# A change to a kernel

A Trainium2 kernel in Tile. Each change is traced through the code before it is run; then its result is given, and at the end why.

## The inputs

From the reference program:

~~~python
kernel_name = 'mk_seq_preln_d1_jaxref_r8_4fe468'
~~~

The reference program's inputs, by name, type and shape:

~~~text
L0_attn_x: float32 [4, 1024, 128]
L0_attn_ln_w: float32 [128]
L0_attn_ln_b: float32 [128]
L0_attn_f_W_in: float32 [512, 128]
L0_attn_f_W_conv: float32 [256, 4]
L0_attn_f_b_conv: float32 [256]
L0_attn_f_W_x: float32 [40, 256]
L0_attn_f_W_dt: float32 [256, 8]
L0_attn_f_b_dt: float32 [256]
L0_attn_f_A_log: float32 [256, 16]
L0_attn_f_D: float32 [256]
L0_attn_f_W_out: float32 [128, 256]
L0_attn_b_W_in: float32 [512, 128]
L0_attn_b_W_conv: float32 [256, 4]
L0_attn_b_b_conv: float32 [256]
L0_attn_b_W_x: float32 [40, 256]
L0_attn_b_W_dt: float32 [256, 8]
L0_attn_b_b_dt: float32 [256]
L0_attn_b_A_log: float32 [256, 16]
L0_attn_b_D: float32 [256]
L0_attn_b_W_out: float32 [128, 256]
L0_ffn_Wqkv: float32 [6, 128, 3072]
L0_ffn_q_scale: float32 [6, 64]
L0_ffn_k_scale: float32 [6, 64]
L0_ffn_Wo: float32 [6, 1024, 128]
L0_ffn_ln_g: float32 [6, 128]
L0_ffn_ln_b: float32 [6, 128]
L0_ffn_W1: float32 [6, 128, 682]
L0_ffn_b1: float32 [6, 682]
L0_ffn_W2: float32 [6, 341, 128]
L0_ffn_b2: float32 [6, 128]
~~~

## The kernel

This version passes the check below. Parts that the changes do not touch are left out, as marked.

~~~python
from functools import partial
from itertools import chain
import concourse.bass as bass
import concourse.tile as tile
from concourse import mybir
from concourse._compat import with_exitstack
from concourse.masks import make_identity
F32 = mybir.dt.float32
BF16 = mybir.dt.bfloat16
AF = mybir.ActivationFunctionType
ALU = mybir.AluOpType
AX = mybir.AxisListType
PSUM = bass.MemoryType.PSUM
DRAM = bass.MemoryType.DRAM
ET = mybir.EngineType
P = 128
B, T, D = 4, 1024, 128
NBLK = T // P
ALLB = B * NBLK
EPS = 1e-5
DI = 256
NC = DI // P
NS = 16
RANK = 8
NX = RANK + 2 * NS
KC = 4
TC = 512
NTC = T // TC
DG = 32
SG = P // DG
NSG = NS // SG
NDG = P // DG
DG8 = P // NS
NJ = DG // DG8
DEPTH = 6
H = 16
DH = 64
W = 32
NHP = H // 2
SB = 256
NSB = T // SB
FI = 341
FM = (128, 128, 85)
NEG = -1e30
LEAST = 1e-24
LIFT = 6.931471805599453
def bc(ap, axis, shape):
    return ap.unsqueeze(axis).to_broadcast(list(shape))
@with_exitstack
def make_consts(ctx, tc, pool, first):
    nc = tc.nc
    c = {}
    c["ident"] = pool.tile([P, P], F32, name="ident")
    make_identity(nc, c["ident"])
    if first:
        flip = c["flip"] = pool.tile([P, P], F32, name="flip")
# ... lines 57 to 61 left out
        ones = pool.tile([P, DG], F32, name="ones")
# ... lines 63 to 67 left out
        states = c["states"] = pool.tile([P, DG], F32, name="states")
# ... lines 69 to 72 left out
    else:
        flip = c["flip"] = pool.tile([P, P], F32, name="flip")
# ... lines 75 to 79 left out
        wide = c["states"] = pool.tile([P, 2 * DG - DG8], F32, name="wide")
# ... lines 81 to 85 left out
        ident16 = c["ident16"] = pool.tile([P, P], BF16, name="ident16")
        nc.vector.tensor_copy(ident16, c["ident"])
        mean = c["mean"] = pool.tile([P, P], F32, name="mean")
        nc.vector.memset(mean, 1.0 / D)
        center = c["center"] = pool.tile([P, P], F32, name="center")
        nc.vector.tensor_tensor(center, c["ident"], mean, ALU.subtract)
        tp = ctx.enter_context(tc.tile_pool(name="t_mask", bufs=1))
        m32 = tp.tile([P, 8, 2 * W], F32, name="m32")
# ... lines 94 to 104 left out
        mask = c["mask"] = pool.tile([P, 8, 2 * W], BF16, name="mask")
        nc.vector.tensor_copy(mask, m32)
        mask0 = c["mask0"] = pool.tile([P, 8, 2 * W], BF16, name="mask0")
# ... lines 108 to 112 left out
def norm_stats(nc, pool, src, n, eps, name):
    mv = pool.tile([P, n, 2], F32, name=f"mv_{name}")
    for i in range(n):
        st = pool.tile([P, 6], F32, name="bnst", bufs=4)
        nc.vector.bn_stats(st, src[:, i, :])
        nc.vector.bn_aggr(mv[:, i, :], st)
    rstd = pool.tile([P, n], F32, name=f"rstd_{name}")
    nc.scalar.activation(rstd, mv[:, :, 1], AF.Ln, bias=eps)
    nc.scalar.activation(rstd, rstd, AF.Exp, scale=-0.5)
    return mv, rstd
def normalize(nc, out, src, mv, rstd, n):
    nc.vector.scalar_tensor_tensor(mv[:, :, 0], mv[:, :, 0], -1.0, rstd, ALU.mult, ALU.mult)
    for i in range(n):
        nc.scalar.activation(
            out[:, i, :], src[:, i, :], AF.Identity, scale=rstd[:, i : i + 1], bias=mv[:, i, 0:1]
        )
# ... lines 129 to 132 left out
):
    nc = tc.nc
    nc.scalar.preload_act_table_set("natural_log_exp_and_others")
    cp = ctx.enter_context(tc.tile_pool(name="m_const", bufs=1))
    c = make_consts(tc, cp, True)
    ident, flip, states = c["ident"], c["flip"], c["states"]
    eps = cp.tile([P, 1], F32, name="m_eps")
    nc.vector.memset(eps, EPS)
    x_tiled = x.rearrange("(n p) d -> p n d", p=P)
    lnwb_sb = cp.tile([P, 2], F32, name="lnwb_sb")
    nc.scalar.dma_start(out=lnwb_sb, in_=lnwb)
    w = []
    for d in range(2):
        wd = {
            "wtap": cp.tile([P, KC, DI], F32, name=f"wtap{d}"),
            "wz": cp.tile([P, DI], F32, name=f"wz{d}"),
            "wx": cp.tile([P, NC, NX], F32, name=f"wx{d}"),
            "wdt": cp.tile([RANK, DI], F32, name=f"wdt{d}"),
            "wout": cp.tile([P, NC, D], F32, name=f"wout{d}"),
            "vec": cp.tile([P, NC, 3], F32, name=f"vec{d}"),
            "nega": cp.tile([P, NC, NDG, NSG], F32, name=f"nega{d}"),
# ... lines 154 to 171 left out
    sp = ctx.enter_context(tc.tile_pool(name="m_seq", bufs=1))
    wp = ctx.enter_context(tc.tile_pool(name="m_work", bufs=2))
    ps = ctx.enter_context(tc.tile_pool(name="m_ps", bufs=4, space=PSUM))
    psd = ctx.enter_context(tc.tile_pool(name="m_psd", bufs=2, space=PSUM))
    psy = ctx.enter_context(tc.tile_pool(name="m_psy", bufs=1, space=PSUM))
    def one(name):
        return ps.tile([P, TC], F32, name=name, tag="bank")
    seq = [None] * B
    def load(b):
        x1 = sp.tile([P, NBLK, D], F32, name="x1b" if b else "x1")
        xl = sp.tile([P, NBLK, D], F32, name="xl")
        s = slice(b * NBLK, (b + 1) * NBLK)
        nc.sync.dma_start(out=x1, in_=x_tiled[:, s, :])
        mv, rstd = norm_stats(nc, sp, x1, NBLK, eps, "x")
        normalize(nc, xl, x1, mv, rstd, NBLK)
        mv, rstd = norm_stats(nc, sp, xl, NBLK, eps, "l")
        nc.gpsimd.tensor_tensor(x1, x1, xl, ALU.add)
        normalize(nc, xl, xl, mv, rstd, NBLK)
        if b:
            nc.sync.dma_start(out=x1_dram[:, s, :], in_=x1)
        seq[b] = (x1, xl)
    def prepare(b, d, out):
# ... lines 194 to 200 left out
        xnT = sp.tile([P, KC - 1 + T], F32, name="xnT")
        nc.gpsimd.memset(xnT[:, 0 : KC - 1], 0.0)
        for t in range(NTC):
# ... lines 204 to 214 left out
            nc.vector.tensor_scalar(
                xnT[:, at : at + TC], pm, lnwb_sb[:, 0:1], lnwb_sb[:, 1:2], ALU.mult, ALU.add
            )
            yield
        pre = sp.tile([P, 2 * NC, T], F32, name="pre", bufs=2)
        for m in range(NC):
            for t, s in enumerate(halves):
                pm = one("pm")
                for k in range(KC):
# ... lines 224 to 227 left out
                    )
                nc.vector.tensor_scalar(pre[:, m, s], pm, vec[:, m, 0:1], None, ALU.add)
                yield
        for m in range(NC):
# ... lines 232 to 239 left out
        xc = pre[:, 0:NC] if b else sp.tile([P, NC, T], F32, name="xc", bufs=2)
        nc.scalar.activation(xc, pre[:, 0:NC], AF.Silu)
        nc.scalar.activation(pre[:, NC:], pre[:, NC:], AF.Silu)
        back = tc.keep_in_program_order(
            nc.scalar.preload_act_table_set("natural_log_exp_and_others")
        )
        gate = dram.tile([NC, P, T], F32, name=f"gate{b}{d}")
        bcd = dram.tile([NX, T], F32, name=f"bcd{b}{d}")
        dts = dram.tile([2, NC, P, T], F32, name=f"dts{b}{d}")
        out += [xc, gate, bcd, dts]
        nc.sync.dma_start(out=gate.rearrange("m p t -> p m t"), in_=pre[:, NC:])
        if b:
            xcs = dram.tile([NC, P, T], F32, name=f"xcs{b}{d}")
            nc.sync.dma_start(out=xcs.rearrange("m p t -> p m t"), in_=xc)
            spilled[b, d] = (xcs, gate, bcd, dts)
        yield
        xdbl = sp.tile([NX, T], F32, name="xdbl")
# ... lines 257 to 266 left out
        for m in range(NC):
            bdt = vec[:, m, 1:2]
            at = []
            for s in halves:
                pm, pv = one("pm"), one("pv")
                e = wp.tile([P, TC], F32, name="e")
                lg = wp.tile([P, TC], F32, name="lg")
# ... lines 274 to 276 left out
                )
                with tc.issue_after(back.ins):
                    nc.scalar.activation(e, pm, AF.Abs, bias=bdt)
                    nc.scalar.activation(pv, pm, AF.Relu, bias=bdt)
                    nc.scalar.activation(e, e, AF.Exp, scale=-1.0)
                    nc.scalar.activation(pm, e, AF.Identity, bias=1.0)
                    nc.scalar.activation(lg, e, AF.Ln, bias=1.0)
                at.append((pm, pv, e, lg))
                yield
            for pm, pv, e, lg in at:
                nc.vector.scalar_tensor_tensor(pm, pm, 1.0, e, ALU.subtract, ALU.subtract)
                nc.vector.tensor_tensor(lg, lg, pm, ALU.subtract)
                nc.vector.tensor_tensor(pv, pv, lg, ALU.add)
                yield
            for s, (pm, pv, e, lg) in zip(halves, at):
# ... lines 292 to 296 left out
    def rows(name, src, at):
        tile_ = sp.tile([P, T], F32, name=name, bufs=2)
        nc.sync.dma_start(
            out=tile_,
            in_=bc(src[at : at + SG, :], 0, [DG, SG, T]),
        )
        return tile_
    def spread(name, src):
        tile_ = sp.tile([P, T], F32, name=name, bufs=5)
        nc.sync.dma_start(
            out=tile_,
            in_=bc(src, 1, [DG, SG, T]),
        )
        return tile_
    def scan(d, ready, m, more):
        wd = w[d]
        xc, gate, bcd, dts = ready
        acc = psy.tile([P, T], F32, name="acc")
        szl = sp.tile([P, T], F32, name="szl")
        nc.sync.dma_start(out=szl, in_=gate[m])
        at = []
        for q in range(NDG):
            ch = slice(q * DG, (q + 1) * DG)
            at.append((spread("dtr", dts[0, m, ch, :]), spread("dtur", dts[1, m, ch, :])))
        for g in range(NSG):
            br, cr = rows("b", bcd, RANK + g * SG), rows("c", bcd, RANK + NS + g * SG)
            hs = []
            for q in range(NDG):
                dtr, dtur = at[q]
                h = wp.tile([P, T], F32, name="h", bufs=6)
                nc.gpsimd.tensor_tensor(h, dtur, br, ALU.mult)
                for t in range(NTC):
                    s = slice(t * TC, (t + 1) * TC)
                    da = psd.tile([P, TC], F32, name="da")
# ... lines 331 to 333 left out
                    nc.vector.tensor_tensor_scan(
                        h[:, s], da, h[:, s], h[:, t * TC - 1 : t * TC] if t else 0.0,
                        ALU.mult, ALU.add,
                    )
                nc.gpsimd.tensor_tensor(h, h, cr, ALU.mult)
                hs.append(h)
                for _ in range(3):
                    next(more, None)
# ... lines 342 to 348 left out
        y = xc[:, m, :]
        nc.vector.scalar_tensor_tensor(y, y, wd["vec"][:, m, 2:3], acc, ALU.mult, ALU.add)
        nc.gpsimd.tensor_tensor(y, y, szl, ALU.mult)
    def project(b, d, y):
        x1 = seq[b][0]
        for q in range(NTC):
            po = one("pm").rearrange("p (a c) -> p a c", c=D)
            for i in range(4):
                k = q * 4 + i
                for m in range(NC):
                    nc.tensor.matmul(
                        po[:, i, :], lhsT=y[:, m, k * P : (k + 1) * P],
                        rhs=w[d]["wout"][:, m, :], start=(m == 0), stop=(m == NC - 1),
                    )
            ks = slice(q * 4, q * 4 + 4)
            if d == 1:
                rev = wp.tile([P, 4, D], F32, name="rev", bufs=1)
                nc.scalar.copy(rev, po)
                po = one("pm").rearrange("p (a c) -> p a c", c=D)
                for i in range(4):
                    nc.tensor.matmul(
                        po[:, i, :], lhsT=flip, rhs=rev[:, 3 - i, :], start=True, stop=True
                    )
                ks = slice(NBLK - 4 - q * 4, NBLK - q * 4)
            nc.vector.scalar_tensor_tensor(x1[:, ks, :], po, 0.5, x1[:, ks, :], ALU.mult, ALU.add)
            yield
    def store(b):
# ... lines 376 to 387 left out
    def rotary(l):
        sc = sp.tile([P, 2, 2, DH], F32, name="rsc")
# ... lines 390 to 394 left out
        for q in range(2):
            tab = sp.tile([P, 4, 4 * DH], F32, name="rtab")
# ... lines 397 to 403 left out
    def fold(l):
        w1s = sp.tile([P, 2 * FI], F32, name="w1s")
        lv = sp.tile([P, 9], F32, name="lv")
        nc.sync.dma_start(out=lv, in_=lvec[l])
        nc.sync.dma_start(out=w1s, in_=w1[l])
        pb = one("pm")
        for g in range(2):
# ... lines 411 to 416 left out
        for g in range(2):
            for n, k in ((slice(3 * g, 3 * g + 2), P), (slice(3 * g + 2, 3 * g + 3), FM[2])):
                nc.vector.tensor_tensor(lv[:k, n], pb[:k, n], lv[:k, n], ALU.add)
        nc.scalar.activation(w1s, w1s, AF.Copy, scale=lv[:, 7:8])
        nc.sync.dma_start(out=w1f[l], in_=w1s)
        nc.sync.dma_start(out=lvf[l], in_=lv)
    units = [(b, d) for b in range(B) for d in range(2)]
    ready = [[] for _ in units]
    for _ in prepare(*units[0], ready[0]):
        pass
    def beside():
        for i in range(1, 4):
            yield from prepare(*units[i], ready[i])
        for l in range(DEPTH):
            yield from rotary(l)
            fold(l)
            yield
        for i in range(4, len(units)):
            yield from prepare(*units[i], ready[i])
    more = beside()
    for d in range(2):
        for m in range(NC):
            scan(d, ready[d], m, more)
        behind = project(0, d, ready[d][0])
        more = chain(behind, more) if d == 0 else chain(more, behind, store(0))
    for _ in more:
        pass
class Beside:
    def __init__(self, ctx, tc, c, one, eps, wout, vecs, alog8, x1_dram, xsa, spilled):
        nc = self.nc = tc.nc
        self.tc, self.c, self.one, self.eps = tc, c, one, eps
        self.x1_dram, self.xsa, self.spilled = x1_dram, xsa, spilled
        cp = ctx.enter_context(tc.tile_pool(name="b_const", bufs=1))
        self.sp = ctx.enter_context(tc.tile_pool(name="b_s", bufs=1))
        self.ps = ctx.enter_context(tc.tile_pool(name="b_ps", bufs=1, space=PSUM))
        self.w = []
        self.streams = 1
        for d in range(2):
            wo = cp.tile([P, NC, D], F32, name=f"b_wout{d}")
            vec = cp.tile([P, NC, 3], F32, name=f"b_vec{d}")
            na = cp.tile([P, NC * P // DG8], F32, name=f"b_nega{d}")
            nc.scalar.dma_start(out=wo, in_=wout[d].rearrange("(c p) k -> p c k", p=P))
            nc.scalar.dma_start(out=vec, in_=vecs[d].rearrange("(c p) k -> p c k", p=P))
            nc.scalar.dma_start(out=na, in_=alog8[d])
            nc.scalar.activation(na, na, AF.Exp)
            nc.vector.tensor_scalar(na, na, -1.0, None, ALU.mult)
            self.w.append((wo, vec, na))
    def start(self):
        self.units = [
            (b, d, t, m)
            for b in range(1, B) for d in range(2) for t in range(NTC) for m in range(NC)
        ]
        self.n = len(self.units) * NDG * NJ
        self.at = dict.fromkeys(("decay", "input", "scan", "output", "fetch", "add", "skip", "gate"), 0)
        self.unit, self.h, self.da, self.acc, self.tail = {}, {}, {}, {}, []
        self.want = "q"
        self.dt = {}, {}
        self.ready = 0
        self.fetched = 0
        self.parts = []
        self.fetch_unit()
        for part in self.parts:
            part()
        self.parts = []
        self.spread_rows(0)
        for n in range(3):
            self.steps(n)
    def next(self, name, n):
        if self.at[name] == n:
            return None
        self.at[name] += 1
        return self.at[name] - 1
    def place(self, n):
        k, u = divmod(n, NJ * NDG)
        j, q = divmod(u, NDG)
        return k, self.units[k], j, q
    def fetch_unit(self):
        k = self.fetched
        self.fetched += 1
        nc, sp = self.nc, self.sp
        b, d, t, m = self.units[k]
        xcs, gate, bcd, _ = self.spilled[b, d]
        s = slice(t * TC, (t + 1) * TC)
        if m == 0:
            self.y = sp.tile([P, NC, TC], F32, name="sy", bufs=2)
            br = sp.tile([P, TC], F32, name="sb", bufs=2)
            cr = sp.tile([P, TC], F32, name="sc", bufs=2)
            self.rows = br, cr
        sz = sp.tile([P, TC], F32, name="ssz", bufs=2)
        self.unit[k] = (self.y, *self.rows, sz)
        def of(name):
            if name in "bc":
                at = RANK if name == "b" else RANK + NS
                nc.sync.dma_start(
                    out=self.unit[k][1 if name == "b" else 2],
                    in_=bc(bcd[at : at + NS, s], 1, [NS, DG8, TC]),
                )
            elif name == "y":
                nc.sync.dma_start(out=self.unit[k][0][:, m, :], in_=xcs[m, :, s])
            else:
                nc.sync.dma_start(out=sz, in_=gate[m, :, s])
        self.parts += [partial(of, name) for name in ("bcyz" if m == 0 else "yz")]
    def spread_rows(self, k):
        self.pb = self.ps.tile([P, TC], F32, name="pb")
        self.nc.scalar.copy(self.pb, self.unit[k][1])
    def steps(self, n):
        _, (b, d, t, m), j, q = self.place(n)
        ch = q * DG + j * DG8
        for x in range(2):
            dt = self.dt[x][n] = self.sp.tile([P, TC], F32, name=f"sdt{x}", bufs=3)
            self.nc.sync.dma_start(
                out=dt,
                in_=bc(
                    self.spilled[b, d][3][x, m, ch : ch + DG8, t * TC : (t + 1) * TC],
                    0, [NS, DG8, TC],
                ),
            )
    def fetch(self):
        n = self.next("fetch", self.n)
        if n is not None and n + 3 < self.n:
            self.steps(n + 3)
    def column(self, n):
        _, (b, d, t, m), j, q = self.place(n)
        return m * (P // DG8) + q * NJ + j
    def decay(self):
        n = self.next("decay", self.n)
        if n is None:
            return
        d = self.place(n)[1][1]
        at = self.column(n)
        da = self.da[n] = self.ps.tile([P, TC], F32, name="da")
        self.nc.scalar.activation(
            da, self.dt[0].pop(n), AF.Exp, scale=self.w[d][2][:, at : at + 1]
        )
    def input(self):
        n = self.next("input", self.n)
        if n is None:
            return
        k, _, j, q = self.place(n)
        h = self.h[n] = self.sp.tile([P, TC], F32, name="sh", bufs=8)
        dt = self.dt[1].pop(n)
        if q % 2:
            self.nc.gpsimd.tensor_tensor(h, dt, self.unit[k][1], ALU.mult)
        else:
            self.nc.vector.tensor_tensor(h, dt, self.pb, ALU.mult)
        if (n + 1) % (2 * NJ * NDG) == 0 and n + 1 < self.n:
            assert len(self.parts) < 4
            self.spread_rows(k + 1)
    def scan(self):
        n = self.next("scan", self.n)
        if n is None:
            return
        t = self.place(n)[1][2]
        at = self.column(n)
        if n % (NTC * NC * NJ * NDG) == 0:
            self.carry = self.sp.tile([P, NC * P // DG8], F32, name="carry", bufs=2)
        h = self.h[n]
        self.nc.vector.tensor_tensor_scan(
            h, self.da.pop(n), h, self.carry[:, at : at + 1] if t else 0.0, ALU.mult, ALU.add
        )
    def output(self):
        n = self.next("output", self.n)
        if n is None:
            return
        k, (b, d, t, m), j, q = self.place(n)
        at = self.column(n)
# ... lines 583 to 586 left out
        u = n % (NJ * NDG)
        if self.fetched == k + 1 < len(self.units) and u >= 8 and self.at["gate"] >= k:
            self.fetch_unit()
        elif self.parts:
            self.parts.pop(0)()
        assert u < NJ * NDG - 4 or self.fetched > k + 1 or k + 1 == len(self.units)
    def add(self):
        g = self.at["add"]
        k, j = divmod(g, NJ)
        if NDG * (g + 1) > self.at["output"] or (j == 0 and self.at["skip"] < k):
            return
        self.at["add"] += 1
        if j == 0:
            self.acc[k] = self.ps.tile([P, TC], F32, name="acc")
        at = DG - DG8 - j * DG8
        for q in range(NDG):
            self.nc.tensor.matmul(
                self.acc[k][q * DG : (q + 1) * DG], lhsT=self.c["states"][:, at : at + DG],
                rhs=self.h.pop(g * NDG + q), start=(j == 0), stop=(j == NJ - 1),
            )
    def skip(self):
        k = self.at["skip"]
        if self.at["add"] < NJ * (k + 1):
            return
        self.at["skip"] += 1
        _, d, _, m = self.units[k]
        ym = self.unit[k][0][:, m, :]
        self.nc.vector.scalar_tensor_tensor(
            ym, ym, self.w[d][1][:, m, 2:3], self.acc.pop(k), ALU.mult, ALU.add
        )
    def gate(self):
        k = self.at["gate"]
        if self.at["skip"] == k:
            return
        self.at["gate"] += 1
        b, d, t, m = self.units[k]
        y, _, _, sz = self.unit.pop(k)
        self.nc.gpsimd.tensor_tensor(y[:, m, :], y[:, m, :], sz, ALU.mult)
        if m == NC - 1:
            self.tail.append(self.project(b, d, t, y))
    def piece(self, kind):
        if not self.tail:
            return
        if self.want != kind:
            return
        self.want = next(self.tail[0], None)
        if self.want is None:
            self.tail.pop(0)
            self.want = "q"
    def project(self, b, d, t, y):
        nc, sp = self.nc, self.sp
        wo = self.w[d][0]
        x1 = sp.tile([P, 4, D], F32, name="sx1", bufs=2)
        at = NBLK - 4 - t * 4 if d else t * 4
        s = slice(b * NBLK + at, b * NBLK + at + 4)
        nc.sync.dma_start(out=x1, in_=self.x1_dram[:, s, :])
        yield "p"
        po = self.one("po").rearrange("p (a c) -> p a c", c=D)
        for i in range(4):
            for m in range(NC):
                nc.tensor.matmul(
                    po[:, i, :], lhsT=y[:, m, i * P : (i + 1) * P], rhs=wo[:, m, :],
                    start=(m == 0), stop=(m == NC - 1),
                )
        yield "q"
        if d:
            rev = sp.tile([P, 4, D], F32, name="srev")
            nc.scalar.copy(rev, po)
            yield "p"
            po = self.one("po").rearrange("p (a c) -> p a c", c=D)
            for i in range(4):
                nc.tensor.matmul(
                    po[:, i, :], lhsT=self.c["flip"], rhs=rev[:, 3 - i, :], start=True, stop=True
                )
            yield "q"
        nc.vector.scalar_tensor_tensor(x1, po, 0.5, x1, ALU.mult, ALU.add)
        self.later(partial(nc.sync.dma_start, out=self.x1_dram[:, s, :], in_=x1))
        if d:
            mv = sp.tile([P, 4, 2], F32, name="mv_s")
            for i in range(4):
                if i == 2:
                    yield "q"
                st = sp.tile([P, 6], F32, name="bnst", bufs=4)
                nc.vector.bn_stats(st, x1[:, i, :])
                nc.vector.bn_aggr(mv[:, i, :], st)
            rstd = sp.tile([P, 4], F32, name="rstd_s")
            nc.scalar.activation(rstd, mv[:, :, 1], AF.Ln, bias=self.eps)
            nc.scalar.activation(rstd, rstd, AF.Exp, scale=-0.5)
            yield "q"
            nc.vector.scalar_tensor_tensor(
                mv[:, :, 0], mv[:, :, 0], -1.0, rstd, ALU.mult, ALU.mult
            )
            xn = sp.tile([P, 4, D], F32, name="srev")
            for i in range(4):
                if i == 2:
                    yield "q"
                nc.scalar.activation(
                    xn[:, i, :], x1[:, i, :], AF.Identity, scale=rstd[:, i : i + 1],
                    bias=mv[:, i, 0:1],
                )
            yield "p"
            pf = self.one("pf")
            for i in range(4):
                nc.tensor.transpose(pf[:, i * P : (i + 1) * P], xn[:, i, :], self.c["ident"])
            yield "q"
            xa, col = self.xsa[b % 2], W + at * P
            nc.vector.tensor_copy(xa[0:64, col : col + TC], pf[0:64])
            nc.scalar.copy(xa[64:128, col + 1 : col + TC + 1], pf[64:128])
            self.streams += t == NTC - 1
LATE, LATER = 30, 60
class Layers:
    def __init__(
        self, ctx, tc, wqkv, tabs, wo, w1f, w2, lvf, xsa, x1_dram, out, wout, vecs, alog8, spilled
    ):
        nc = self.nc = tc.nc
        self.tc, self.xsa, self.x1_dram, self.out = tc, xsa, x1_dram, out
        self.dram = (wqkv, tabs, wo, w1f, w2, lvf)
        cp = ctx.enter_context(tc.tile_pool(name="t_const", bufs=1))
        self.c = make_consts(tc, cp, False)
        self.eps = cp.tile([P, 1], F32, name="t_eps")
        nc.vector.memset(self.eps, EPS)
        self.least, self.raised, self.lift = (
            cp.tile([P, 1], F32, name=f"t_{k}") for k in ("least", "raised", "lift")
        )
        nc.vector.memset(self.least, -LEAST)
        nc.vector.memset(self.raised, LEAST * 2.0 ** 20)
        nc.vector.memset(self.lift, LIFT)
        self.wp = ctx.enter_context(tc.tile_pool(name="t_w", bufs=1))
        self.sp = ctx.enter_context(tc.tile_pool(name="t_s", bufs=1))
        self.ps = ctx.enter_context(tc.tile_pool(name="t_ps", bufs=5, space=PSUM))
        self.weights, self.pending, self.clock = {}, [], 0
        self.count = dict.fromkeys(USES, 0)
        self.kT = self.sp.tile([P, NHP, W + SB], F32, name="kT")
        self.beside = Beside(
            ctx, tc, self.c, self.one, self.eps, wout, vecs, alog8, x1_dram, xsa, spilled
        )
        self.beside.later = self.later
    def one(self, name):
        return self.ps.tile([P, 512], F32, name=name, tag="bank")
    def halves(self, name):
        return self.one(name), self.one(name)
    def weight(self, name, t):
        w = self.weights[name]
        self.count[name] += 1
        if self.count[name] % (NSB * USES[name]) == 0 and self.tile_at(t, 1):
            for part in self.parts(name, (t.l + 1) % DEPTH):
                self.later(part, LATER if name in ("wos", "w2s") else LATE)
        return w
    def later(self, transfer, late=LATE):
        self.pending.append((self.clock + late, transfer))
        self.pending.sort(key=lambda x: x[0])
    def load(self, name, l):
        for part in self.parts(name, l):
            part()
    def parts(self, name, l):
        wqkv, _, wo, w1f, w2, lvf = self.dram
        tile_ = partial(self.wp.tile, dtype=F32, name=name)
        if name in ("w0", "w1", "w2"):
            a = int(name[1]) * H * DH
            w = tile_([P, H * DH])
            pairs = [
                (w[:, i : i + 256], wqkv[l, :, a + i : a + i + 256]) for i in range(0, H * DH, 256)
            ]
        elif name == "wos":
            w = tile_([P, NHP, D])
            of = wo[l].rearrange("(h p) m -> p h m", p=P)
            pairs = [(w[:, i : i + 2], of[:, i : i + 2]) for i in range(0, NHP, 2)]
        elif name == "w1s":
            w = tile_([P, 2 * FI])
            pairs = [(w[:, i : i + 341], w1f[l, :, i : i + 341]) for i in range(0, 2 * FI, 341)]
        elif name == "w2s":
            w = tile_([P, 3, D])
            pairs = [
                (w[0 : FM[m], m, :], w2[l, m * P : m * P + FM[m], :]) for m in range(3)
            ]
        else:
            w = tile_([P, 9])
            pairs = [(w, lvf[l])]
        self.weights[name] = w
        return [partial(self.nc.sync.dma_start, out=to, in_=of) for to, of in pairs]
    def table(self, t):
        t.tab = self.sp.tile([P, 2, 4, DH], F32, name="tab", bufs=2)
        self.nc.sync.dma_start(
            out=t.tab.rearrange("p n k e -> p n (k e)"),
            in_=self.dram[1][t.l, :, 2 * t.sb : 2 * t.sb + 2, :],
        )
    def tokens(self, t, i):
        at = W + (2 * t.sb + i) * P
        return self.xsa[t.b % 2][:, at : at + P]
    def q(self, t, i, a, g):
        w = self.weight(f"w{a}", t)
        pq = t.bank["q", i, a, g] = self.one("pq")
        self.nc.tensor.matmul(
            pq, lhsT=self.tokens(t, i), rhs=w[:, g * 512 : (g + 1) * 512], start=True, stop=True
        )
    def sq(self, t, i, a, g):
        sq = t.tile(self.sp, "sq", (i, a), [P, H, DH], 2)
        pq = t.bank["q", i, a, g].rearrange("p (h e) -> p h e", e=DH)
        self.nc.scalar.activation(sq[:, g * 8 : g * 8 + 8], pq, AF.Square)
    def rr(self, t, i, a, g):
        self.rotary(t, i, a, g, t.tile(self.sp, "r", (i, a), [P, H, DH], 4), 0)
    def ro(self, t, i, a, g):
        self.rotary(t, i, a, g, t.tile(self.sp, "rot", (i, a), [P, H, DH], 2), 1)
    def rotary(self, t, i, a, g, out, x):
        pq = t.bank["q", i, a, g].rearrange("p (h e) -> p h e", e=DH)
        tab = bc(t.tab[:, i, 2 * a + x, :], 1, [P, 8, DH])
        self.nc.vector.tensor_tensor(out[:, g * 8 : g * 8 + 8], pq, tab, ALU.mult)
        if (i, a, g, x) == LAST_ROTARY and self.tile_at(t, 2):
            self.later(partial(self.table, self.tile_at(t, 2)))
    def n(self, t, i, a):
        n2 = t.tile(self.sp, "n2", i, [P, 2, H], 4)
        self.nc.vector.tensor_reduce(n2[:, a, :], t.tiles["sq", (i, a)], AX.X, ALU.add)
    def ra(self, t, i, a, x):
        r, rot = t.tiles["r", (i, a)], t.tiles["rot", (i, a)]
        to, of = slice(x * W, x * W + W), slice(W - x * W, 2 * W - x * W)
        self.nc.gpsimd.tensor_tensor(r[:, :, to], r[:, :, to], rot[:, :, of], ALU.add)
    def nr(self, t, i):
        nc, n2 = self.nc, t.tiles["n2", i]
        nc.scalar.activation(n2, n2, AF.Relu, bias=self.least)
        nc.scalar.activation(n2, n2, AF.Ln, scale=2.0 ** 20, bias=self.raised)
        nc.scalar.activation(n2, n2, AF.Exp, scale=-0.5, bias=self.lift)
    def rs(self, t, i, a):
        r, n2 = t.tiles["r", (i, a)], t.tiles["n2", i]
        self.nc.gpsimd.tensor_tensor(r, r, bc(n2[:, a, :], 2, [P, H, DH]), ALU.mult)
    def v(self, t, i, g):
        w = self.weight("w2", t)
        pv = t.bank["v", i, g] = self.one("pv")
        self.nc.tensor.matmul(
            pv, lhsT=self.tokens(t, i), rhs=w[:, g * 512 : (g + 1) * 512], start=True, stop=True
        )
    def va(self, t, i, g):
        v = t.tile(self.sp, "v", i, [P, H * DH], 4)
        self.nc.scalar.copy(v[:, g * 512 : (g + 1) * 512], t.bank["v", i, g])
    def vs(self, t, i):
        nc, v = self.nc, t.tiles["v", i]
        vs = t.tile(self.sp, "vs", i, [P, H * DH], 4)
        if t.sb == 0 and i == 0:
            nc.gpsimd.memset(vs[0:W], 0.0)
        else:
            before = t.tiles["v", 0] if i else self.tile_at(t, -1).tiles["v", 1]
            nc.sync.dma_start(out=vs[0:W], in_=before[P - W : P])
        nc.sync.dma_start(out=vs[W:P], in_=v[0 : P - W])
    def kc(self, t):
        if t.sb == 0:
            self.nc.gpsimd.memset(self.kT[:, :, 0:W], 0.0)
        else:
            self.nc.gpsimd.tensor_copy(self.kT[:, :, 0:W], self.kT[:, :, SB : SB + W])
    def t(self, t, i, a, g):
        rf = t.tiles["r", (i, a)].rearrange("p h e -> p (h e)")
        pt = t.bank["t", i, a, g] = self.one("pt")
        for j in range(4):
            self.nc.tensor.transpose(
                pt[:, j * P : (j + 1) * P],
                rf[:, (g * 4 + j) * P : (g * 4 + j + 1) * P], self.c["ident"],
            )
    def qk(self, t, i, a, g):
        if a:
            dst = self.kT[:, :, W + i * P : W + (i + 1) * P]
        else:
            dst = t.tile(self.sp, "qT", 0, [P, NHP, SB])[:, :, i * P : (i + 1) * P]
        self.nc.scalar.copy(
            dst[:, g * 4 : g * 4 + 4], t.bank["t", i, a, g].rearrange("p (h t) -> p h t", t=P)
        )
    def s(self, t, g):
        mask = self.c["mask0"] if t.sb == 0 else self.c["mask"]
        for par in range(2):
            sim = t.bank["s", g, par] = self.one("sim")
            self.nc.tensor.matmul(
                sim, lhsT=self.c["ident16"], rhs=mask.rearrange("p a j -> p (a j)"),
                start=True, stop=False,
            )
        self.products(t, g, range(2))
    def z(self, t, g):
        self.products(t, g, range(2, 4))
    def products(self, t, g, js):
        qT, kT = t.tiles["qT", 0], self.kT
        for j in js:
            for x in range(2):
                for r in range(4):
                    at = P * (r // 2) + 64 * x + W * (r % 2)
                    for par in range(2):
                        rows = slice(64 * par, 64 * par + 64)
                        col = (j * 2 + x) * 64
                        self.nc.tensor.matmul(
                            t.bank["s", g, par][r * W : (r + 1) * W, col : col + 64],
                            lhsT=qT[rows, g * 4 + j, at : at + W],
                            rhs=kT[rows, g * 4 + j, at : at + 2 * W],
                            start=False, stop=(j == 3 and x == 1),
                        )
    def mx(self, t, g, par):
        mx = t.tile(self.sp, "mx", g, [P, 16], 2)
        sv = t.bank["s", g, par].rearrange("p (n j) -> p n j", j=2 * W)
        self.nc.vector.tensor_reduce(mx[:, par * 8 : par * 8 + 8], sv, AX.X, ALU.max)
    def e(self, t, g, par):
        e = t.tile(self.sp, "e", g, [P, 16, 2 * W], 2)
        s = slice(par * 8, par * 8 + 8)
        sv = t.bank["s", g, par].rearrange("p (n j) -> p n j", j=2 * W)
        self.nc.vector.tensor_tensor(
            e[:, s], sv, bc(t.tiles["mx", g][:, s], 2, [P, 8, 2 * W]), ALU.subtract
        )
    def ex(self, t, g):
        e = t.tiles["e", g]
        self.nc.scalar.activation(e, e, AF.Exp)
    def sm(self, t, g):
        sm = t.tile(self.sp, "sm", g, [P, 16], 2)
        self.nc.vector.tensor_reduce(sm, t.tiles["e", g], AX.X, ALU.add)
        self.nc.vector.reciprocal(sm, sm)
    def ew(self, t, g):
        e = t.tiles["e", g]
        self.nc.gpsimd.tensor_tensor(e, e, bc(t.tiles["sm", g], 2, [P, 16, 2 * W]), ALU.mult)
    def te(self, t, g, par):
        ef = t.tiles["e", g].rearrange("p (h x) j -> p h (x j)", x=2)
        pe = t.bank["te", g, par] = self.one("pe")
        for j in range(4):
            self.nc.tensor.transpose(
                pe[:, j * P : (j + 1) * P], ef[:, par * 4 + j, :], self.c["ident"]
            )
    def at(self, t, g, par):
        at = t.tile(self.sp, "at", (g, par), [P, 4, P], 4)
        self.nc.scalar.copy(at, t.bank["te", g, par].rearrange("p (h t) -> p h t", t=P))
    def w(self, t, g):
        for x in range(2):
            t.bank["w", g, x] = self.one("po")
        self.weighted(t, g, range(2))
    def y(self, t, g):
        self.weighted(t, g, range(2, 4))
    def weighted(self, t, g, js):
        for j in js:
            for r in range(4):
                v = t.tiles["v" if r % 2 else "vs", r // 2]
                for par in range(2):
                    col = (g * 8 + 2 * j + par) * DH
# ... lines 919 to 925 left out
                            rhs=t.tiles["at", (g, par)][rows, j, r * W : (r + 1) * W],
                            start=True, stop=True,
                        )
    def oe(self, t, g, x):
        o = t.tile(self.sp, "o", g, [P, 4, SB], 2)
        self.nc.scalar.copy(
            o.rearrange("p j (b x t) -> p x (j b) t", x=2, t=64)[:, x],
            t.bank["w", g, x].rearrange("p (n t) -> p n t", t=64),
        )
    def pw(self, t, g):
        wos = self.weight("wos", t)
        if g == 0:
            t.bank["pw"] = self.one("pw")[:, 0:SB]
        for h in range(4):
            self.nc.tensor.matmul(
                t.bank["pw"], lhsT=wos[:, g * 4 + h, :], rhs=t.tiles["o", g][:, h, :],
                start=(g == 0 and h == 0), stop=(g == 1 and h == 3),
            )
    def xfc(self, t):
        xf = t.tile(self.sp, "xf", 0, [P, SB + 1], 3)
        if t.sb == 0:
            self.nc.gpsimd.memset(xf[64:128, 0:1], 0.0)
        else:
            before = self.tile_at(t, -1).tiles["xf", 0]
            self.nc.scalar.copy(xf[64:128, 0:1], before[64:128, SB : SB + 1])
    def xf(self, t):
        xa, at, xf = self.xsa[t.b % 2], t.sb * SB, t.tiles["xf", 0]
        for rows, o in ((slice(0, 64), 0), (slice(64, 128), 1)):
            self.nc.vector.tensor_tensor(
                xf[rows, o : o + SB], t.bank["pw"][rows],
                xa[rows, W + o + at : W + o + at + SB], ALU.add,
            )
    def pd(self, t):
        pd = t.bank["pd"] = self.one("pd")[:, 0:SB]
        self.nc.tensor.matmul(
            pd, lhsT=self.c["center"], rhs=t.tiles["xf", 0][:, 0:SB], start=True, stop=True
        )
    def fsq(self, t):
        self.nc.scalar.activation(
            t.tile(self.sp, "fsq", 0, [P, SB]), t.bank["pd"], AF.Square
        )
    def xnc(self, t):
        self.nc.scalar.copy(t.tile(self.sp, "xn", 0, [P, SB]), t.bank["pd"])
    def pvar(self, t):
        pv = t.bank["pvar"] = self.one("pvar")[:, 0:SB]
        self.nc.tensor.matmul(
            pv, lhsT=self.c["mean"], rhs=t.tiles["fsq", 0], start=True, stop=True
        )
    def fl(self, t):
        sq, pv = t.tiles["fsq", 0], t.bank["pvar"]
        self.nc.scalar.activation(sq, pv, AF.Ln, bias=self.eps)
        self.nc.scalar.activation(pv, sq, AF.Exp, scale=-0.5)
    def xn(self, t):
        xn = t.tiles["xn", 0]
        self.nc.vector.tensor_tensor(xn, t.bank["pvar"], xn, ALU.mult)
    def pg(self, t, m):
        k = FM[m]
        w1s = self.weight("w1s", t)
        pg = t.bank["pg", m] = self.one("pg")[:k, 0:SB]
        self.nc.tensor.matmul(
            pg, lhsT=w1s[:, FI + m * P : FI + m * P + k], rhs=t.tiles["xn", 0],
            start=True, stop=True,
        )
    def ge(self, t, m):
        k = FM[m]
        ge = t.tile(self.sp, "ge", 0, [P, 3, SB])
        lv = self.weight("lv", t)
        self.nc.scalar.activation(
            ge[:k, m, :], t.bank["pg", m], AF.Identity, bias=lv[:k, 3 + m : 4 + m]
        )
    def gelu(self, t):
        nc, ge = self.nc, t.tiles["ge", 0]
        nc.scalar.activation(ge[:, 0:2, :], ge[:, 0:2, :], AF.Gelu)
        nc.scalar.activation(ge[: FM[2], 2, :], ge[: FM[2], 2, :], AF.Gelu)
        nc.scalar.preload_act_table_set("natural_log_exp_and_others")
    def pa(self, t, m):
        k = FM[m]
        w1s = self.weight("w1s", t)
        pa = t.bank["pa", m] = self.one("pa")[:k, 0:SB]
        self.nc.tensor.matmul(
            pa, lhsT=w1s[:, m * P : m * P + k], rhs=t.tiles["xn", 0], start=True, stop=True
        )
    def gm(self, t, m):
        k = FM[m]
        ge, lv = t.tiles["ge", 0], self.weight("lv", t)
        self.nc.vector.scalar_tensor_tensor(
            ge[:k, m, :], t.bank["pa", m], lv[:k, m : m + 1], ge[:k, m, :], ALU.add, ALU.mult
        )
    def py(self, t, m):
        k = FM[m]
        w2s = self.weight("w2s", t)
        if m == 0:
            t.bank["py"] = self.one("py")[:, 0:SB]
        self.nc.tensor.matmul(
            t.bank["py"], lhsT=w2s[:k, m, :], rhs=t.tiles["ge", 0][:k, m, :],
            start=(m == 0), stop=(m == 2),
        )
    def xs(self, t):
        xa, at, xf = self.xsa[t.b % 2], t.sb * SB, t.tiles["xf", 0]
        lv = self.weight("lv", t)
        for rows, o in ((slice(0, 64), 0), (slice(64, 128), 1)):
            self.nc.vector.scalar_tensor_tensor(
                xa[rows, W + o + at : W + o + at + SB], t.bank["py"][rows], lv[rows, 6:7],
                xf[rows, o : o + SB], ALU.add, ALU.add,
            )
    def finish(self, b):
        nc, sp = self.nc, self.sp
        out_tiled = self.out.rearrange("(n p) d -> p n d", p=P)
        xa = self.xsa[b % 2]
        for q in range(2):
            s = slice(b * NBLK + q * 4, b * NBLK + q * 4 + 4)
            x1 = self.beside.sp.tile([P, 4, D], F32, name="sx1", bufs=2)
            nc.sync.dma_start(out=x1, in_=self.x1_dram[:, s, :])
            xT = self.beside.sp.tile([P, 4 * P], F32, name="srev")
            at = W + q * 4 * P
            nc.vector.tensor_copy(xT[0:64], xa[0:64, at : at + 4 * P])
            nc.scalar.copy(xT[64:128], xa[64:128, at + 1 : at + 1 + 4 * P])
            yield "p"
            pt = self.one("pt")
            for i in range(4):
                nc.tensor.transpose(
                    pt[:, i * P : (i + 1) * P], xT[:, i * P : (i + 1) * P], self.c["ident"]
                )
            yield "q"
            nc.vector.tensor_tensor(x1, pt.rearrange("p (a c) -> p a c", c=D), x1, ALU.add)
            self.later(partial(nc.sync.dma_start, out=out_tiled[:, s, :], in_=x1))
            if q == 0:
                yield "q"
    def tile_at(self, t, i):
        k = t.k + i
        return self.tiles[k] if k < len(self.tiles) else None
    def run(self):
        keys = [(l, b, sb) for b in range(B) for l in range(DEPTH) for sb in range(NSB)]
        self.tiles = [Tile(k, *key) for k, key in enumerate(keys)]
        n = len(self.tiles)
        per = DEPTH * NSB
        beside = self.beside
        order = []
        for word in ORDER.split():
            name, back = word.split("-")
            args = [int(x) for x in name.lstrip("abcdefghijklmnopqrstuvwxyz")]
            order.append((name.rstrip("0123456789"), args, int(back)))
        for name in USES:
            self.load(name, 0)
        for t in self.tiles[0:2]:
            self.table(t)
        beside.start()
        def aside(name, *args):
            getattr(beside, name)(*args)
        last = max(back for _, _, back in order) - AHEAD
        for k in range(-AHEAD, n + last):
            if (k - last) % per == 0 and 0 < k - last < n:
                beside.tail.append(self.finish((k - last) // per - 1))
            for i, (name, args, back) in enumerate(order):
                if name in ASIDE:
                    aside(*ASIDE[name].split())
                elif 0 <= k + AHEAD - back < n:
                    getattr(self, name)(self.tiles[k + AHEAD - back], *args)
                self.clock += 1
                if i % 6 == 0 and self.pending and self.pending[0][0] <= self.clock:
                    self.pending.pop(0)[1]()
            if k == -AHEAD:
                for name in FIRST.split() * 8:
                    aside(name)
            if (k + AHEAD + 1) % per == 0 and k + AHEAD + 1 < n:
                assert beside.streams > (k + AHEAD + 1) // per
        for _ in self.finish(B - 1):
            pass
        for _, transfer in self.pending:
            transfer()
ORDER = """
rr000-1 xd-0 sq000-1 q010-1 at01-3 ew1-3 xn-4 xp-0 q011-1 rr001-1 sq001-1 rr010-1 v11-3 ro010-1
ro001-1 xq-0 sq011-1 t100-2 rr011-1 ro011-1 sq010-1 pg0-4 va11-3 qk100-2 vs0-3 t110-2 xi-0 n00-1
n01-1 xr-0 t101-2 ge0-4 ra000-1 pg1-4 vs1-3 pg2-4 qk110-2 ra001-1 qk101-2 s0-2 z0-2 xa-0 t111-2
mx00-2 xi-0 ge1-4 ra011-1 ge2-4 gelu-4 mx01-2 e00-2 e01-2 qk111-2 pa2-4 q100-1 gm2-4 sq100-1
ra010-1 xt-0 ex0-2 xd-0 te10-3 w0-3 pa1-4 xi-0 ro100-1 rr100-1 sm0-2 at10-3 y0-3 te11-3 xp-0
oe00-3 q110-1 oe01-3 gm1-4 xr-0 xq-0 at11-3 rr110-1 pa0-4 ro110-1 nr0-1 xd-0 w1-3 xo-0 q111-1
gm0-4 xr-0 y1-3 sq110-1 xt-0 q101-1 sq111-1 xi-0 oe10-3 v00-2 ew0-2 oe11-3 xi-0 s1-2 rs01-1 xo-0
rr111-1 ro111-1 t011-1 rs00-1 xa-0 xd-0 xt-0 ro101-1 rr101-1 sq101-1 z1-2 va00-2 ra110-1 n11-1
xr-0 pw0-3 xd-0 ra100-1 mx10-2 t000-1 mx11-2 xi-0 qk000-1 e10-2 pw1-3 e11-2 qk011-1 xp-0 n10-1
py0-4 xf-3 te00-2 py1-4 pd-3 kc-1 nr1-1 py2-4 v01-2 xt-0 xq-0 v10-2 ex1-2 xr-0 at00-2 xy-0 xs-4
xa-0 t001-1 xnc-3 sm1-2 t010-1 ra101-1 xd-0 xo-0 fsq-3 ra111-1 va01-2 rs10-1 va10-2 rs11-1 xo-0
xt-0 xr-0 xo-0 pvar-3 q000-0 xt-0 qk001-1 te01-2 ro000-0 qk010-1 xg-0 xfc-2 fl-3 xo-0 q001-0
"""
ASIDE = {
    "xd": "decay", "xi": "input", "xr": "scan", "xo": "output", "xt": "fetch", "xa": "add", "xy": "skip",
    "xg": "gate", "xp": "piece p", "xq": "piece q",
}
FIRST = "input decay scan output fetch add skip gate"
AHEAD = 1
LAST_ROTARY = (1, 0, 1, 0)
USES = {"w0": 4, "w1": 4, "w2": 4, "wos": 2, "w1s": 6, "w2s": 3, "lv": 7}
class Tile:
    def __init__(self, k, l, b, sb):
        self.k, self.l, self.b, self.sb = k, l, b, sb
        self.tiles, self.bank = {}, {}
    def tile(self, pool, name, key, shape, bufs=1):
        if (name, key) not in self.tiles:
            self.tiles[name, key] = pool.tile(shape, F32, name=name, bufs=bufs)
        return self.tiles[name, key]
@with_exitstack
def tile_kernel(ctx, tc, a, out):
    nc = tc.nc
    dram = ctx.enter_context(tc.tile_pool(name="x1", bufs=1, space=DRAM))
    x1_dram = dram.tile([P, ALLB, D], F32, name="x1_dram")
    tabs = dram.tile([DEPTH, P, NBLK, 4 * DH], F32, name="tabs")
    w1f = dram.tile([DEPTH, P, 2 * FI], F32, name="w1f")
    lvf = dram.tile([DEPTH, P, 9], F32, name="lvf")
    xpool = ctx.enter_context(tc.tile_pool(name="xs", bufs=1))
    xsa = [xpool.tile([P, W + 1 + T], F32, name=f"xsa{b}") for b in range(2)]
    for b in range(2):
        nc.gpsimd.memset(xsa[b][:, 0 : W + 1], 0.0)
    spilled = {}
    mamba(
        tc, dram, a["x"], a["lnwb"], a["win"], a["wconv"], a["wx"], a["wdt"], a["wout"], a["vecs"],
        a["alog"], x1_dram, xsa, spilled, a["rope"], a["qks"], tabs, a["w1"], a["lvec"], w1f, lvf
    )
    layers = Layers(
        ctx, tc, a["wqkv"], tabs, a["wo"], w1f, a["w2"], lvf, xsa, x1_dram, out,
        a["wout"], a["vecs"], a["alog8"], spilled
# ... lines 1146 to 1148 left out
def rotary_tables():
    import numpy as np
    half = np.arange(0, DH, 2, dtype=np.float64)
    t = np.arange(T, dtype=np.float64)
    freqs = t[:, None] * (1.0 / 10000.0 ** (half / DH))[None, :]
    base = (half + 0.4 * DH) / (1.4 * DH)
    scale = base[None, :] ** ((t - T // 2) / (W // 2))[:, None]
    two = lambda v: np.concatenate([v, v], -1)
    cos, scale = two(np.cos(freqs)), two(scale)
    sin = np.concatenate([np.sin(freqs), -np.sin(freqs)], -1)
    q, k = 8.0 * scale, 1.0 / scale
    return np.concatenate([cos * q, sin * q, cos * k, sin * k], -1).astype(np.float32)
def layout(inputs):
    import numpy as np
    def arr(name):
        return np.asarray(inputs[name])
    m = {k: [arr(f"L0_attn_{d}_{k}") for d in "fb"] for k in (
        "W_in", "W_conv", "b_conv", "W_x", "W_dt", "b_dt", "A_log", "D", "W_out")}
# ... lines 1167 to 1173 left out
    lvec[:, :, 6], lvec[:, :, 7], lvec[:, :, 8] = f["b2"], f["ln_g"], f["ln_b"]
    return {
        "x": arr("L0_attn_x").reshape(B * T, D),
        "lnwb": np.stack([arr("L0_attn_ln_w"), arr("L0_attn_ln_b")], -1),
# ... lines 1178 to 1191 left out
        "qks": np.stack([f["q_scale"], f["k_scale"]]),
        "wo": f["Wo"], "w1": f["W1"], "w2": f["W2"], "lvec": lvec,
        "rope": rotary_tables(),
    }
def kernel(**inputs):
# ... lines 1197 to 1199 left out
    nc = bacc.Bacc("TRN2", target_bir_lowering=False, num_devices=1)
    arrays, args = {}, {}
    for name, a in layout(inputs).items():
        a = np.ascontiguousarray(a)
        arrays[f"in_{name}"] = a
        args[name] = nc.dram_tensor(
            f"in_{name}", a.shape, mybir.dt.from_np(a.dtype), kind="ExternalInput"
        ).ap()
    out = nc.dram_tensor("out_0", (B * T, D), F32, kind="ExternalOutput").ap()
    with tile.TileContext(nc) as tc:
        tile_kernel(tc, args, out)
    r = run_bass_kernel_spmd(nc, [arrays], core_ids=[0])
    return np.asarray(r.results[0]["out_0"]).reshape(B, T, D)
~~~

## The check

Each version is built for the chip and then run in the instruction-level simulator with its race detector on. The run must end, and the outputs must be finite and agree with the reference within bounds. A version can fail by a data race, a semaphore race, a deadlock, NaN or inf, wrong values, a read of memory that it has not written, or a refusal by the build. The simulator fills memory that was never written with NaN and refuses most reads of bytes that still belong to an earlier tile. Tile gives a tile its slot at its first write; tiles of one tag take their slots in the order in which the code first writes them, while other ready work may be reordered; a deadlock over slots is found when the kernel is built.

## Change 1, to the kernel above

~~~diff
--- before.py
+++ after.py
@@ -624,6 +624,8 @@
         self.nc.gpsimd.tensor_tensor(y[:, m, :], y[:, m, :], sz, ALU.mult)
         if m == NC - 1:
             self.tail.append(self.project(b, d, t, y))
+    def over(self):
+        return self.at["gate"] == len(self.units) and not self.tail
     def piece(self, kind):
         if not self.tail:
             return
@@ -791,7 +793,8 @@
         pq = t.bank["q", i, a, g].rearrange("p (h e) -> p h e", e=DH)
         tab = bc(t.tab[:, i, 2 * a + x, :], 1, [P, 8, DH])
         self.nc.vector.tensor_tensor(out[:, g * 8 : g * 8 + 8], pq, tab, ALU.mult)
-        if (i, a, g, x) == LAST_ROTARY and self.tile_at(t, 2):
+        t.rotary += 1
+        if t.rotary == 16 and self.tile_at(t, 2):
             self.later(partial(self.table, self.tile_at(t, 2)))
     def n(self, t, i, a):
         n2 = t.tile(self.sp, "n2", i, [P, 2, H], 4)
@@ -1060,11 +1063,19 @@
         n = len(self.tiles)
         per = DEPTH * NSB
         beside = self.beside
-        order = []
-        for word in ORDER.split():
-            name, back = word.split("-")
-            args = [int(x) for x in name.lstrip("abcdefghijklmnopqrstuvwxyz")]
-            order.append((name.rstrip("0123456789"), args, int(back)))
+        tables = []
+        for words in (ORDER, LAST_ORDER):
+            order = []
+            for word in words.split():
+                name, back = word.split("-")
+                args = [int(x) for x in name.lstrip("abcdefghijklmnopqrstuvwxyz")]
+                order.append((name.rstrip("0123456789"), args, int(back)))
+            tables.append(order)
+        done = set()
+        def operation(name, args, k):
+            if 0 <= k < n and (name, *args, k) not in done:
+                done.add((name, *args, k))
+                getattr(self, name)(self.tiles[k], *args)
         for name in USES:
             self.load(name, 0)
         for t in self.tiles[0:2]:
@@ -1072,15 +1083,22 @@
         beside.start()
         def aside(name, *args):
             getattr(beside, name)(*args)
-        last = max(back for _, _, back in order) - AHEAD
+        last = max(back for order in tables for _, _, back in order) - AHEAD
+        order = tables[0]
         for k in range(-AHEAD, n + last):
             if (k - last) % per == 0 and 0 < k - last < n:
                 beside.tail.append(self.finish((k - last) // per - 1))
+            if order is tables[0] and beside.over():
+                order = tables[1]
+                for j in range(k - last - AHEAD, k):
+                    for name, args, back in order:
+                        if name not in ASIDE:
+                            operation(name, args, j + AHEAD - back)
             for i, (name, args, back) in enumerate(order):
                 if name in ASIDE:
                     aside(*ASIDE[name].split())
-                elif 0 <= k + AHEAD - back < n:
-                    getattr(self, name)(self.tiles[k + AHEAD - back], *args)
+                else:
+                    operation(name, args, k + AHEAD - back)
                 self.clock += 1
                 if i % 6 == 0 and self.pending and self.pending[0][0] <= self.clock:
                     self.pending.pop(0)[1]()
@@ -1107,18 +1125,29 @@
 xa-0 t001-1 xnc-3 sm1-2 t010-1 ra101-1 xd-0 xo-0 fsq-3 ra111-1 va01-2 rs10-1 va10-2 rs11-1 xo-0
 xt-0 xr-0 xo-0 pvar-3 q000-0 xt-0 qk001-1 te01-2 ro000-0 qk010-1 xg-0 xfc-2 fl-3 xo-0 q001-0
 """
+LAST_ORDER = """
+pg2-4 mx01-2 e00-2 pg1-4 te10-3 e01-2 ge0-4 xfc-3 te11-3 ge2-4 ra001-1 ge1-4 ra010-1 at10-3 w0-3
+q100-1 at11-3 ex0-2 y0-3 ra011-1 n00-1 n01-1 rr100-1 nr0-1 q110-1 rs01-1 oe00-3 oe01-3 sq100-1
+ro100-1 w1-3 sq110-1 q111-1 y1-3 rr110-1 sq111-1 v01-2 oe10-3 oe11-3 ro110-1 rr111-1 v00-2
+va01-2 q101-1 ro111-1 sq101-1 s1-2 va00-2 n11-1 gelu-4 ro101-1 vs0-2 rs00-1 rr101-1 pw0-3 z1-2
+sm0-2 ra111-1 pw1-3 pa0-4 ew0-2 mx10-2 mx11-2 e10-2 pa2-4 pa1-4 ra101-1 e11-2 xf-3 ex1-2 gm0-4
+gm2-4 t011-1 te00-2 gm1-4 n10-1 te01-2 qk011-1 at00-2 at01-2 ra100-1 t000-1 py0-4 ra110-1 t001-1
+py1-4 pd-3 nr1-1 py2-4 v11-2 qk000-1 fsq-3 xs-4 xnc-3 pvar-3 xp-0 rs10-1 qk001-1 va11-2 rs11-1
+q000-0 xq-0 fl-3 kc-1 t101-1 q001-0 sq000-0 sm1-2 xn-3 sq001-0 v10-2 ro000-0 qk101-1 va10-2
+q010-0 rr000-0 t010-1 ro001-0 sq010-0 t110-1 rr001-0 rr010-0 t100-1 q011-0 qk010-1 ew1-2 ro010-0
+t111-1 qk110-1 qk100-1 s0-1 vs1-2 rr011-0 z0-1 ra000-0 qk111-1 ro011-0 mx00-1 pg0-3 sq011-0
+"""
 ASIDE = {
     "xd": "decay", "xi": "input", "xr": "scan", "xo": "output", "xt": "fetch", "xa": "add", "xy": "skip",
     "xg": "gate", "xp": "piece p", "xq": "piece q",
 }
 FIRST = "input decay scan output fetch add skip gate"
 AHEAD = 1
-LAST_ROTARY = (1, 0, 1, 0)
 USES = {"w0": 4, "w1": 4, "w2": 4, "wos": 2, "w1s": 6, "w2s": 3, "lv": 7}
 class Tile:
     def __init__(self, k, l, b, sb):
         self.k, self.l, self.b, self.sb = k, l, b, sb
-        self.tiles, self.bank = {}, {}
+        self.tiles, self.bank, self.rotary = {}, {}, 0
     def tile(self, pool, name, key, shape, bufs=1):
         if (name, key) not in self.tiles:
             self.tiles[name, key] = pool.tile(shape, F32, name=name, bufs=bufs)
~~~

### Trace

1. The diff, hunk by hunk.
- `Beside.over`: new predicate on `at["gate"]` and `tail`; no instruction.
- `rotary`: the `tab` prefetch (tag "tab", bufs=2) for tile k+2 fires on the 16th rotary call of tile k.
- `run`, parsing: two tables; `operation` skips any (name, args, tile) already in `done`.
- `run`, loop: `last` taken over both tables; one switch to `LAST_ORDER`, with a catch-up loop that ticks neither `clock` nor `pending`.
- `LAST_ORDER`: new issue order; touches tag "bank" of `t_ps` (bufs=5), the tags of `t_s`, `kT`, `xsa`, the weights.
- `LAST_ROTARY` removed; `Tile.rotary` added.

2. Rotary count. rr and ro over i, a, g give 16 calls per tile. In `ORDER` the last is rr101-1, which is (1,0,1,0), so nothing moves before the switch. With `done`, each tile still gets exactly 16 calls.

3. The switch. `last` = 4 − 1 = 3, n = 96. There are 24 units of 16 steps, 384 in all. `ORDER` holds six xd per trip, so the side work ends near k = 63 plus the tail. `finish(0)` and `finish(1)` enter `tail` at k = 27 and 51, `finish(2)` at 75. Call the switch trip K, roughly 64 to 74. `LAST_ORDER` keeps xp and xq once each. `finish(2)` needs q, p, q, q, p, q and one call more, well inside the 24 trips left.

4. What the catch-up issues. Only words whose `back` shrank are new, at j = K−1, in `LAST_ORDER` order:
- tile K−2: v11, va11, v10 (done), ew1, vs1; also vs0-2 earlier in the table;
- tile K−3: xn, pg0;
- tile K: sq000, sq001, q010, rr000, ro001, sq010, rr001, rr010, q011, ro010, rr011, ra000, ro011, sq011;
- tile K−1: t101, qk101, t110, t100, t111, qk110, qk100, s0, z0, qk111, mx00.

Two words grew. xfc moves from 2 to 3; at trip K it names tile K−2, already done. at01 shrinks from 3 to 2 and is caught up for tile K−2 after its te01-2, issued in trip K−1.

5. Are the producers issued before each caught-up reader? `vs0` of K−2 reads `v` 0 of K−2 (va00-2, va01-2, done) and `v` 1 of K−3 (va11-3, done). `vs1` follows va11. `xn` reads `pvar` after fl-3. t10x and t11x need rs10-1 and rs11-1, issued in trip K−1. `s0` computes `at = P*(r//2) + 64*x + W*(r%2)`, up to 224, so it reads both i halves of `qT` and `kT` for g = 0. qk000-1 and qk010-1 are done, and qk110 and qk100 stand just before s0. No reader lacks its writer.

6. Does the steady `LAST_ORDER` keep `kT` ordered? `kc-1` copies `kT[:, :, SB:SB+W]`, the last 32 columns of the previous tile's i = 1 half. qk110-1 and qk111-1 overwrite them later in the trip. qk011-1 comes before kc but writes i = 0. The previous tile's s1-2 and z1-2 precede qk011-1, kc and the first `qT` write, qk000-1. Tile tracks the single `kT` tile, so program order becomes waits.

7. Layer dependence through `xsa`. q000-0 at trip k reads tile k+1, the same sb as tile k−3 one layer before. `xs-4` writes tile k−3 and stands before q000-0. `tokens` at column W+at for rows 64:128 reads the column written by the previous sb. Rows 64:128 of xs cover W+1+at onward, so column W+at of tile T is rewritten by xs of T−1, at trip T+2. The readers of i = 0 of T are q0xx (trip T−1) and v00-2, v01-2 (trip T+1). All precede that write.

8. Weight reloads. `weight` calls `parts` at the last use of a layer, which at once rebinds `self.weights[name]` to a fresh tile; the DMAs follow 30 or 60 ticks later, one per six words.
- w0: last use q101-1 of sb = 3 at word 44 of trip k; the next tile's q000-0 at word 100 of the same trip. Due at word 74, four parts pop at 78, 84, 90, 96. q000 and q001 read all four. This fits only when `pending` is otherwise nearly clear.
- In the same trip k (tile k has sb = 3): w1's last use q111-1 is word 33, due at 63, popping at 66, 72, 78, 84 if sorted first. The table from rr101-1 (word 53) is due at 83.
- Sorted: w1 ×4 (63), w0 ×4 (74), tab (83). Pops: 66, 72, 78, 84 for w1; 90, 96, 102, 108 for w0.

9. Recount of positions, since step 8 decides. Line 1 has 15 words (0–14), line 2 has 14 (15–28), line 3 has 13 (29–41), line 4 has 14 (42–55), line 5 has 15 (56–70), line 6 has 14 (71–84), line 7 has 14 (85–98).
- q111-1 is index 31; the clock after it is 32, but `later` reads 31, so it is due at 61 and pops at 60 (clock 61), 66, 72, 78.
- q101-1 is index 43, due at 73: pops at 84, 90, 96, 102.
- q000-0 is index 99 and reads columns 0:512, parts 0 and 1, issued at 84 and 90.
- q001-0 is index 104 and reads parts 2 and 3, issued at 96 and 102.
- q010-0 comes later, with w1 loaded. Step 8's offsets are corrected; the order holds with two words to spare, unless older entries intrude.

10. Do older entries intrude? In this trip tile k−3 has sb = 0, k−2 sb = 1, k−1 sb = 2; none ends a layer. The table for rr101 is index 54, due at 84, sorted after w0. The `finish` store is queued from xq at index 100 of an earlier trip, due at index 130 − 130, popping early in the next trip.

11. Other weights.
- w2: last use v10-2 at about index 108, due early in the next trip, pops at about 12–30; v01-2 is index 35 and reads parts 2 and 3. The table has already popped at 108.
- w1s: last use pa1-4 at index 65, due 95; pg0-3 near index 128 follows.
- lv: last use xs-4 at 91, due 121; ge0-4 is index 6 of the next trip.
- w2s: py2-4 at 87, due 147; py0 at 82 of the next trip.
- Queue in that trip: w1s 96, 102; tab 108; lv 120 or 126. All precede their readers.
- wos: pw1 at 58, due 118; read at 55 of the next trip.

12. The catch-up without ticks. A reload triggered or still pending there could be read unwritten. v11 of K−2 is w2's last use; v01 at index 35 of trip K follows a due time of 30, with pops at 30, 36, 42, 48, if K−2 has sb = 3. pg0 of K−3 reads w1s, reloaded after pa0-4 mid trip K−1, so it is done. The w2 case depends on K mod 4, which the left-out lines of `output` and the tail timing prevent fixing.

13. PSUM slots at the switch. Live after trip K−1: q000, q001, te01 and pvar of the old schedule. The catch-up frees te01 (at01) first, uses one for v11, frees pvar (xn), then q000 and q001 are released by rr000 and rr001 while q010 and t101 rotate. q011 stays until sq011; s0 takes two; pg0 one. The peak is five: s0's pair, pg0, q011 and t111, the last freed by qk111 before pg0. Trip K starts with three live, as in the steady state.

14. Forecast. No certain fault follows. The possible ones are an unwritten w2 read if K−2 ends a layer, and a slot deadlock on "bank". The riskiest steady access is q001-0 reading w0 part 3, closed by the pop at index 102 under `if i % 6 == 0 and self.pending`. A pass is the more likely outcome.

Verdict before the run: it passes the check (chance of passing: 66 in 100).

### Result

The version read memory that it had not written, or went out of bounds.

~~~text
RuntimeError: Attempt to read data for sbuf tensor w0_43161 (id: 4213) accessed memory that's potentially conflicting with
  - w0_41003 (line 748, id: 4054)
~~~

## Trying a fix

The message says that a read of the newer `w0` met bytes still held by the older `w0`: part of the reload was not issued. Step 9 miscounts. In `LAST_ORDER`, q111-1 is word 32 and its `w1` reload falls due at 62; the pop at 60 comes at clock 61, so its four parts leave at 66, 72, 78, 84. The `w0` reload, due at 73 from q101-1, leaves at 90, 96, 102, 108. But q001-0 is word 105 and reads columns 512:1024, parts 2 and 3; part 3 leaves at 108. The shortened table set this off. A repair must issue all eight parts before word 105. Popping every fourth word under `LAST_ORDER` does so and leaves both issue orders and their PSUM rotation alone.

~~~diff
--- before.py
+++ after.py
@@ -1101,5 +1101,6 @@
                     operation(name, args, k + AHEAD - back)
                 self.clock += 1
-                if i % 6 == 0 and self.pending and self.pending[0][0] <= self.clock:
+                every = 6 if order is tables[0] else 4
+                if i % every == 0 and self.pending and self.pending[0][0] <= self.clock:
                     self.pending.pop(0)[1]()
             if k == -AHEAD:
~~~

Under the second table `w1` now leaves at 64, 68, 72, 76 and `w0` at 80, 84, 88, 92, all before q000-0 at word 100. Each transfer is queued only after the old tile's last use, so an earlier issue overwrites nothing still needed. The other reloads keep their slack. The remaining risk is the switch: step 12's `w2` case needs trip K-2 to end a layer, and the likely switch trip, 66, avoids it. A pass is likely. Chance of passing: 83 in 100.

The patched version passed the check.

The run confirms that the patched cadence lets every read of the reloaded tiles find its bytes; it was not run on a chip. The patch cures the fault and gives up nothing of the change. "must issue all eight parts before word 105" is too strong for every repair, though this queue does drain `w1` first: `w0` needs parts 0 and 1 before 100, the others before 105, while `w1` may wait until q010-0 at 114. The `w2` case needs tile K-2, not trip K-2, to end a layer. The switch trip 66 rests partly on left-out lines of `output`.

## Why change 1 failed

The rule comes from the code: `weight` calls `parts` at a layer's last use, which binds a fresh tile at once (`self.weights[name] = w`, same slot, bufs=1), so each part's DMA has to be issued before the first reader of its columns. Nothing in `pending` ties a transfer to that reader; only the word counts do.

In `ORDER`, with nothing older queued, `w0` popped at 144 to 162, before q000-0 (168) and q001-0 (178), and that distance protected the read.

A chip would be harmed too (not run). The DMA follows the read in program order, so the matmul would use the previous layer's weights for heads 12 to 15.

The trace in hindsight. Step 8 had the right pops: "66, 72, 78, 84 for w1; 90, 96, 102, 108 for w0". Its words 33 for q111-1 and 44 for q101-1 were each one too high, which did not move the pops. Step 9 overturned them with "q111-1 is index 31", although its own line start of 29 gives ro100-1 29, w1-3 30, sq110-1 31, q111-1 32.

Other miscounts in steps 9 to 11:
- The seventh row of `LAST_ORDER` has 15 words, so q000-0 is 100 and q001-0 is 105.
- rr101-1 is 53, v01-2 is 36, py2-4 is 88, xs-4 is 92, v10-2 is 110, pg0-3 is 138, xq-0 is 101, pw0-3 is 54.
- A trip has 140 words, not 130, so step 10's `finish` store is due at word 131 of the same trip.
- In the trips of step 11 the table pops at 84, not 108, and `w2` pops at 0 to 18 of the next trip, not 12 to 30.

Step 3 asks for "one call more" after q, p, q, q, p, q, but the sixth call already ends `finish`. Step 4 says "Two words grew"; only xfc did. Step 13's peak of five counts t111 and pg0 together, although t111 is freed by qk111 before pg0; at most four are live in the catch-up.

Step 14 then closed the risk on "the pop at index 102", a two-word margin that rested on the miscounts of step 9.

The `w2` risk of step 12 is not what the message names. The patched version keeps the same tickless catch-up and would not cure that case: parts 2 and 3 would leave at 40 and 44 of trip K, after v01-2 at 36. Since that version passed, the case is not met at this switch trip; a change that moves the switch could meet it.

To carry over. When a change reorders an issue table while deferred loads drain at a fixed cadence, index every word exactly and simulate the queue, including entries due earlier. Confirm that each part of a reloaded tile is issued before its first reader, and recount any margin smaller than one pop interval.
